# A change to a kernel

A Trainium2 kernel in raw Bass. Each change is traced through the code before it is run; then its result is given, and at the end why.

## The inputs

The reference program's inputs, by name, type and shape:

~~~text
x: float32 [8, 256, 128]
ctx_1024: float32 [8, 1601, 128]
itok_BxSx64_0_2047: int32 [8, 256, 64]
L0_xattn_Wq: float32 [128, 128]
L0_xattn_bq: float32 [128]
L0_xattn_Wkv: float32 [128, 256]
L0_xattn_bkv: float32 [256]
L0_xattn_Wo: float32 [128, 128]
L0_xattn_bo: float32 [128]
L0_ffn_w1: float32 [8, 352, 128]
L0_ffn_w2: float32 [8, 128, 352]
L0_ffn_w3: float32 [8, 352, 128]
L0_ffn_new_w1: float32 [1, 352, 128]
L0_ffn_new_w2: float32 [1, 128, 352]
L0_ffn_new_w3: float32 [1, 352, 128]
L0_ffn_gate_weight: float32 [8, 128]
L0_ffn_new_gate_weight: float32 [1, 128]
L0_ffn_gate_bias: float32 [1]
L1_xattn_W_q: float32 [128, 128]
L1_xattn_W_kv_down: float32 [128, 128]
L1_xattn_W_kv_up: float32 [256, 128]
L1_xattn_W_out: float32 [128, 128]
L1_ffn_gate_w: float32 [8, 128]
L1_ffn_w_gate: float32 [8, 128, 176]
L1_ffn_w_up: float32 [8, 128, 176]
L1_ffn_w_down: float32 [8, 176, 128]
L1_ffn_sw_gate: float32 [128, 176]
L1_ffn_sw_up: float32 [128, 176]
L1_ffn_sw_down: float32 [176, 128]
L1_ffn_shared_gate_w: float32 [1, 128]
~~~

## The kernel

This version passes the check below. Parts that the changes do not touch are left out, as marked.

~~~python
import numpy as np
import concourse.bass as bass
from concourse import mybir
from contextlib import ExitStack
P = 128
NB, NQ, D = 8, 256, 128
NS = NQ // P
NK = 1601
NK1 = 256
NIDX = 64
H, HD = 16, 8
NP = H // 2
SLOT = 64
KC = (NK + P - 1) // P
KLAST = NK - (KC - 1) * P
KC1 = NK1 // P
V1 = HD + 1
QPART = (0, 1, 2, 0, 1, 0)
KPART = (0, 0, 0, 1, 1, 2)
NT = len(QPART)
KROWS = NT * HD
MROWS = KROWS + 3
SCALE = float(HD) ** -0.5
EPS = 1e-5
NE = 9
# ... lines 26 to 28 left out
NEG = -1e30
CWP = 32
CWR = 2 * CWP + NE
NPS = 6
NHV = 6
QD = 32
TWO_ONES = float(np.array([1.0, 1.0], np.float32).view(np.uint16)[1::2].copy().view(np.float32)[0])
NM = 4
KM = (NK + NM - 1) // NM
MMAX = 512
def rows(c, total):
    return min(P, total - c * P)
def build(nc, x, ctx_in, itok, Wq, bq, Wkv, bkv, Wo, bo, w1, w2, w3, nw1, nw2, nw3, gw, ngw, gb,
          Wq1, Wd1, Wu1, Wout1, gw1, wg, wu, wd, swg, swu, swd, sgw, out):
    f32, bf16, i32, u32 = mybir.dt.float32, mybir.dt.bfloat16, mybir.dt.int32, mybir.dt.uint32
    ALU, ACT, AX = mybir.AluOpType, mybir.ActivationFunctionType, mybir.AxisListType.X
    k_parts = nc.dram_tensor("k_parts", [3, P, NK], bf16, kind="Internal").ap()
    k1_parts = nc.dram_tensor("k1_parts", [3, P, NK1], bf16, kind="Internal").ap()
    with ExitStack() as es:
        def sb(name, shape, dt=f32):
            return es.enter_context(nc.sbuf_tensor(name, shape, dt))
        def psum(name, width):
            return es.enter_context(nc.psum_tensor(name, [P, width], f32))
# ... lines 52 to 61 left out
        sel = [sb("sel0", [CWR, F0], bf16), sb("sel1", [CWR, F1], bf16)]
        sq_nat = sb("sq_nat", [P, 5, P])
        ident, identb = sb("ident", [P, P]), sb("identb", [P, P], bf16)
        iota_i, iota_f, iotab = sb("iota_i", [P, P], i32), sb("iota_f", [P, P]), sb("iotab", [P, P], bf16)
        comb = sb("comb", [P, 2 * V1])
# ... lines 67 to 73 left out
        kf, kres = big[:, 0:NK], big[:, 1602:1602 + NK]
        kpart = [big[:, 3204 + 802 * t:3204 + 802 * (t + 1)].bitcast(bf16)[:, 0:NK] for t in range(3)]
        w1_nat = big[:, 0:NC0 * P].rearrange("p (c d) -> p c d", d=P)
        w3_nat = big[:, 4096:4096 + NC0 * P].rearrange("p (c d) -> p c d", d=P)
        kst = sb("kst", [P, NP, NK + 1], bf16)
        w2_nat = kst[:, :, :].rearrange("p a k -> p (a k)").bitcast(f32)[:, 0:F0]
        k1st = sb("k1st", [P, NP, NK1], bf16)
        vaug, v1aug = sb("vaug", [P, KC, H, V1]), sb("v1aug", [P, KC1, H, V1])
        ctx_sb, ctxT = sb("ctx_sb", [P, KC, D]), sb("ctxT", [P, NK])
        cT = sb("cT", [P, NK1])
        kpart1 = [sb(f"kpart1_{t}", [P, NK1], bf16)[:, :] for t in range(3)]
        qs, qres = sb("qs", [P, NS, H, HD]), sb("qres", [P, NS, H, HD])
        qst = sb("qst", [P, NS, H, SLOT], bf16)
        qa = sb("qa", [P, NP, NS, P], bf16)
        qb = sb("qb", [P, 2, 2, NQ], bf16)
        mx = sb("mx", [P, 2, NS, 2, NM])
        mx1 = sb("mx1", [P, NP, 2, NS])
        nm, nmr = sb("nm", [P, 2, NS, 2]), sb("nmr", [P, NS, 2])
        probs = sb("probs", [P, NPS, 512])
        kf1, kres1 = probs[:, 2, 0:NK1], probs[:, 2, NK1:2 * NK1]
        oT = sb("oT", [P, NQ])
        raw = sb("raw", [P, NS, H, V1])
        att, attT = sb("att", [P, NS, H, HD]), sb("attT", [P, NQ])
        rec = sb("rec", [P, NS, H])
        idx_i, idx_f = sb("idx_i", [P, NS, NIDX], i32), sb("idx_f", [P, NS, NIDX])
        idx_t, idx_hi, idx_lo = (sb(n, [P, P]) for n in ("idx_t", "idx_hi", "idx_lo"))
        idx_c = sb("idx_c", [P, P, 2], bf16)
        cntT = sb("cntT", [P, KC1, NQ])
        maskT, maskq = sb("maskT", [P, KC1, NQ], bf16), sb("maskq", [P, NS, NK1], bf16)
        lz, le, ls = sb("lz", [P, NS, NE]), sb("le", [P, NS, NE]), sb("ls", [P, NS, NE])
        lneg, lsum, lrec = sb("lneg", [P, NS]), sb("lsum", [P, NS]), sb("lrec", [P, NS])
# ... lines 105 to 110 left out
        th, gt, hu = (big[:, 5632 + 768 * k:5632 + 768 * (k + 1)].rearrange("p (n q) -> p n q", q=NQ) for k in range(3))
        hid = probs[:, 0:2, :].rearrange("p a (b q) -> p (a b) q", b=2)
        a0, a1 = psum("a0", 1024), psum("a1", 1024)
        bs = [psum(f"b{k}", 512) for k in range(3)]
        ob = psum("ob", 512)
        quarter = [a0[:, 0:512], a0[:, 512:1024], a1[:, 0:512], a1[:, 512:1024]]
        gu_bank = quarter[0:3]
        cb_bank = bs[0:2]
        cnt_bank = [bs[1], ob]
        side_bank = [bs[2][:, :], quarter[3]]
        bsb = [b[:, :].bitcast(bf16) for b in bs]
        all_bank = [(bs[2][:, :].bitcast(bf16), quarter[3].bitcast(bf16)), (bsb[0], bsb[1])]
        norm_bank, q_bank = [quarter[3], quarter[0]], [bs[2][:, :], quarter[2]]
        first_sem = [None]
        def sem(name):
            s = es.enter_context(nc.semaphore(name))
            if first_sem[0] is None:
                first_sem[0] = s.num
            last_sem[0] = s.num
            return s
# ... lines 131 to 134 left out
        q_psum, qst_ready, all_psum, all_read = (sem(n) for n in ("q_psum", "qst_ready", "all_psum", "all_read"))
# ... lines 136 to 138 left out
        pair_ready, pair_read, m1_ready = sem("pair_ready"), sem("pair_read"), sem("m1_ready")
        b1_ready, b1_read, pv1_done, oT1_ready = (sem(n) for n in ("b1_ready", "b1_read", "pv1_done", "oT1_ready"))
# ... lines 141 to 158 left out
        def meet(eng, k):
            eng.drain().then_inc(met, 1)
            eng.wait_ge(go[k], 1)
            eng.sem_clear(go[k])
        class Steps:
            def __init__(self, eng, s):
                self.eng, self.s, self.n = eng, s, 0
            def do(self, ins):
                self.n += 1
                ins.then_inc(self.s, 1)
            def wait(self):
                self.eng.wait_ge(self.s, self.n)
            def link(self, ins):
                self.do(ins)
                self.wait()
# ... lines 174 to 190 left out
        def _(sp):
            def load_x(b):
                sp.dma_start(xs[0][:, :, :], x[b].rearrange("a (s p) d -> p (a s) d", p=P)).then_inc(x_in, 16)
                sp.dma_start(idx_i[:, :, :], itok[b].rearrange("a (s p) k -> p (a s) k", p=P)).then_inc(idx_in, 16)
            def load_ctx(b):
                sp.dma_start(ctx_sb[:, 0:KC - 1, :],
                             ctx_in[b, 0:(KC - 1) * P, :].rearrange("a (c p) d -> p (a c) d", p=P)).then_inc(ctx_in_s, 16)
                sp.dma_start(ctx_sb[0:KLAST, KC - 1, :],
                             ctx_in[b, (KC - 1) * P:NK, :].rearrange("a k d -> (a k) d")).then_inc(ctx_in_s, 16)
            def spread(parts, scratch, dst, done, filled, ready):
                for t in range(3):
# ... lines 202 to 205 left out
                    for hh in range(2):
                        for term in range(NT):
                            if KPART[term] == t:
                                r = SLOT * hh + HD * term
                                sp.dma_start(dst[r:r + HD, :, 0:src.shape[3]], src[hh]).then_inc(filled, 16)
            sp.dma_start(w1_nat[:, 0:22, :], w1.rearrange("e i d -> (e i) d").rearrange("(c p) d -> p c d", p=P)).then_inc(w_in, 16)
            sp.dma_start(w1_nat[:, 22:24, :], nw1[0, 0:256, :].rearrange("(c p) d -> p c d", p=P)).then_inc(w_in, 16)
# ... lines 213 to 217 left out
            sp.dma_start(w2_nat[:, 8 * I0:F0], nw2[0]).then_inc(w_in, 16)
            sp.dma_start(sq_nat[:, 0, :], Wq1).then_inc(w_in, 16)
            sp.dma_start(sq_nat[:, 1, :], Wd1).then_inc(w_in, 16)
            sp.dma_start(sq_nat[:, 2:4, :], Wu1.rearrange("(c p) d -> p c d", p=P)).then_inc(w_in, 16)
            sp.dma_start(sq_nat[:, 4, :], Wout1).then_inc(w_in, 16)
            for k, (a, b) in enumerate(((gw, ngw), (gw1, sgw))):
                sp.dma_start(gT_nat[k][0:8, :], a).then_inc(w_in, 16)
# ... lines 225 to 260 left out
            with sp.Fori(0, NB) as i:
# ... lines 262 to 272 left out
                sp.wait_ge(att_done, 2)
                spread(kpart1, k1_parts, k1st, kw1_done, k1st_in, kp1_ready)
                sp.wait_ge(x_ready, 4)
                sp.dma_start(out[bass.ds(i, 1)].rearrange("a (s p) d -> p (a s) d", p=P), xs[4][:, :, :]).then_inc(out_stored, 16)
                close()
            sp.wait_ge(out_stored, 16)
        NH0 = NP * NS * NM
        PARTS = NS * NM
        NG = (KC + 1) // 2
        NX, NX1 = NP * KC, NP * KC1
        Q_AT, O_AT, C_AT = KC - 3, 1, 5
        CTX = 2
        START, LEAD, LAG = 10, 12, 3
        fills0 = [("q", 0)]
        for x in range(NX):
            p, c = divmod(x, KC)
            fills0.append(("e", x))
            if c == C_AT and p >= 1:
                fills0.append(("c", p - 1))
            if c == Q_AT and p + 1 < NP:
                fills0.append(("q", p + 1))
        fills0.append(("c", NP - 1))
        fills1 = [("q", 0)]
        for p in range(NP):
            fills1 += [("e", 2 * p), ("e", 2 * p + 1)]
            if p + 1 < NP:
                fills1.append(("q", p + 1))
            if p >= 2:
                fills1.append(("c", p - 2))
        fills1 += [("c", NP - 2), ("c", NP - 1)]
        COUNT = (20, 36, 96, 108)
        fill0, fill1 = ({f: n for n, f in enumerate(fills)} for fills in (fills0, fills1))
        def group(x):
            return NG * (x // KC) + x % KC // 2
        def pair_rows(x):
            return probs[:, x % NPS, :].rearrange("p (h q) -> p h q", h=2)
        @block.tensor
        def _(pe):
            def keep_clock(n):
                for _ in range(n):
                    pe.matmul(quarter[1], identb[:, :], identb[:, :].unsqueeze(1).to_broadcast([P, 4, P]), start=True, stop=True)
            def norm_T(n, last):
                pe.wait_ge(ln_ready, n)
                for s in range(NS):
                    m = pe.transpose(norm_bank[not last][:, s * P:(s + 1) * P], xn[:, s, :], ident[:, :])
                m.then_inc(xT_psum, 1)
            def project(n, src, w, last):
                pe.wait_ge(xT_ready, n)
                for s in range(NS):
                    m = pe.matmul(q_bank[not last][:, s * P:(s + 1) * P], src[:, s * P:(s + 1) * P], w, start=True, stop=True)
                m.then_inc(q_psum, 1)
            def all_queries(n, layer):
                pe.wait_ge(qst_ready, n)
                for half in range(2):
                    for k in range(8):
                        p, s = divmod(half * 8 + k, NS)
                        m = pe.transpose(all_bank[layer][half][:, k * P:(k + 1) * P],
                                         qst[:, s, 2 * p:2 * p + 2, :].rearrange("p h r -> p (h r)"), identb[:, :])
                    m.then_inc(all_psum, 1)
            def index_T():
                pe.wait_ge(idxf_ready, 1)
                pe.transpose(quarter[3][:, NQ:NQ + P], idx_f[:, :, :].rearrange("p s k -> p (s k)"), ident[:, :]).then_inc(idxT_psum, 1)
            def pair_queries(p, e, ready, b_rdy, b_rd):
                pe.wait_ge(ready, p + 1)
                if e >= 3:
                    pe.wait_ge(b_rd, e - 2)
                for s in range(NS):
                    m = pe.transpose(bsb[e % 3][:, s * P:(s + 1) * P],
                                     qst[:, s, 2 * p:2 * p + 2, :].rearrange("p h r -> p (h r)"), identb[:, :])
                m.then_inc(b_rdy, 1)
            def attend_T(layer):
                pe.wait_ge(at_ready, layer + 1)
                for s in range(NS):
                    m = pe.transpose(quarter[0][:, s * P:(s + 1) * P], att[:, s, :, :].rearrange("p h d -> p (h d)"), ident[:, :])
                m.then_inc(atT_psum, 1)
            def attend_out(layer, w):
                pe.wait_ge(atT_ready, layer + 1)
                for s in range(NS):
                    m = pe.matmul(quarter[2][:, s * P:(s + 1) * P], attT[:, s * P:(s + 1) * P], w, start=True, stop=True)
                m.then_inc(o_psum, 1)
            def max_part(k):
# ... lines 354 to 362 left out
                m.then_inc(part_ready, 1)
            def combine(p, e, o_rdy, b_rdy, b_rd):
                pe.wait_ge(o_rdy, p + 1)
                pe.wait_ge(b_rd, e - 2)
                for s in range(NS):
                    m = pe.matmul(bs[e % 3][:, s * 2 * V1:(s + 1) * 2 * V1], oT[:, s * P:(s + 1) * P], comb[:, :],
                                  start=True, stop=True)
                m.then_inc(b_rdy, 1)
# ... lines 371 to 396 left out
                def parts(upto):
                    while done[0] < min(upto, NH0):
                        max_part(done[0])
                        done[0] += 1
# ... lines 401 to 421 left out
            def context_T(g):
                if g == 3:
                    pe.wait_ge(ctxT_ready, 1)
                for c in range(4 * g, min(4 * g + 4, KC)):
                    kn = rows(c, NK)
                    m = pe.transpose(bs[g % 3][:, (c % 4) * P:(c % 4) * P + kn], ctx_sb[0:kn, c, :], ident[0:kn, 0:kn])
                m.then_inc(ctxT_psum, 1)
            def count(q0, q1):
                if q0 == 0:
                    pe.wait_ge(onehot_ready, NP)
                    pe.wait_ge(onehotv_ready, NP)
                    pe.wait_ge(b_read, len(fills0))
                for q in range(q0, q1):
                    for s in range(NS):
                        cnt = cnt_bank[s][:, 0:P * KC1].rearrange("p (q c) -> p q c", c=KC1)
                        m = pe.matmul(cnt[:, q, :], onehot[s * NIDX:(s + 1) * NIDX, q, :], idx_c[s * NIDX:(s + 1) * NIDX, q, :],
                                      start=True, stop=True)
                if q1 == P:
                    m.then_inc(cnt_psum, 1)
            def mask_T():
                pe.wait_ge(x_ready, 2)
                for n in range(NS * KC1):
                    s, c = divmod(n, KC1)
                    m = pe.transpose(ob[:, :].bitcast(bf16)[:, n * P:(n + 1) * P], maskT[:, c, s * P:(s + 1) * P], identb[:, :])
                m.then_inc(maskq_psum, 1)
            def attention1():
                pe.wait_ge(maskq_ready, 1)
                pe.wait_ge(side_act, 8)
                def max_pair(p):
                    bank = (a0, a1)[p % 2]
                    if p % 4 == 0:
                        pe.wait_ge(all_read, p // 4 + 1)
                    if p >= 2:
                        pe.wait_ge(pair_read, p - 1)
                    for hh in range(2):
                        o = SLOT * hh
                        cols = bank[:, hh * 512:(hh + 1) * 512].rearrange("p (s k) -> p s k", s=NS)
                        for s in range(NS):
                            pe.matmul(cols[:, s, :], identb[:, :], maskq[:, s, :], start=True, stop=False)
                            m = pe.matmul(cols[:, s, :], qa[o:o + SLOT, p, s, :], k1st[o:o + SLOT, p, :], start=False, stop=True)
                    m.then_inc(pair_ready, 1)
                def scores1(x):
                    e = fill1["e", x]
                    p, c = divmod(x, KC1)
                    if c == 0:
                        pe.wait_ge(b1_read, fill1["q", p] + 1)
                    if e >= 3:
                        pe.wait_ge(b1_read, e - 2)
                    pe.matmul(bs[e % 3][:, :], identb[:, :], maskT[:, c, :].unsqueeze(1).to_broadcast([P, 2, NQ]), start=True, stop=False)
                    pe.matmul(bs[e % 3][:, :], k1st[:, p, c * P:(c + 1) * P], qb[:, p % 2, :, :].rearrange("p h q -> p (h q)"),
                              start=False, stop=True).then_inc(b1_ready, 1)
                def weigh1(p):
                    pe.wait_ge(mulv, p + 1)
                    pe.wait_ge(mulp, p + 1)
                    if p >= 1:
                        pe.wait_ge(oT1_ready, p)
                    for c in range(KC1):
                        for hh in range(2):
                            q = QD * (2 * hh + c)
                            m = pe.matmul(ob[q:q + V1, 0:NQ], v1aug[:, c, 2 * p + hh, :],
                                          probs[:, (KC1 * p + c) % NPS, hh * NQ:(hh + 1) * NQ],
                                          start=True, stop=True, tile_position=(0, q))
                    m.then_inc(pv1_done, 1)
                max_pair(0)
                max_pair(1)
                for kind, n in fills1:
                    if kind == "q":
                        pair_queries(n, fill1[kind, n], m1_ready, b1_ready, b1_read)
                        if n == 0:
                            max_pair(2)
                        if n >= 2:
                            weigh1(n - 2)
                    elif kind == "e":
                        scores1(n)
                        if n % 2 == 1 and n // 2 + 3 < NP:
                            max_pair(n // 2 + 3)
                        if n == NX1 - 1:
                            weigh1(NP - 2)
                    else:
                        if n == NP - 1:
                            weigh1(NP - 1)
                        combine(n, fill1[kind, n], oT1_ready, b1_ready, b1_read)
                pe.drain().then_inc(att_done, 1)
            def next_keys(g):
                if g == 0:
                    pe.wait_ge(ctxT_ready, 4)
                if g >= 2:
                    pe.wait_ge(side_act, g - 1)
                n = min(MMAX, NK - g * MMAX)
                pe.matmul(side_bank[g % 2][:, 0:n], wkv_sb[:, 0:D], ctxT[:, g * MMAX:g * MMAX + n],
                          start=True, stop=True).then_inc(side_psum, 1)
            def next_values(g0, g1):
                for g in range(g0, g1):
                    pe.wait_ge(side_act, g + 3)
                    for c in range(4 * g, min(4 * g + 4, KC)):
                        kn = rows(c, NK)
                        m = pe.matmul(side_bank[g % 2][0:kn, (c % 4) * P:(c % 4 + 1) * P], ctxT[:, c * P:c * P + kn], wkv_sb[:, D:2 * D],
                                      start=True, stop=True)
                    m.then_inc(side_psum, 1)
            def next_latent1():
                pe.wait_ge(side_act, 8)
                pe.matmul(side_bank[0][:, 0:NK1], wd1T[:, :], ctxT[:, 0:NK1], start=True, stop=True).then_inc(side1_psum, 1)
            def next_keys1():
                pe.wait_ge(side1_act, 1)
                pe.matmul(side_bank[1][:, 0:NK1], wu1T[:, 0:D], cT[:, :], start=True, stop=True).then_inc(side1_psum, 1)
                for c in range(KC1):
                    m = pe.matmul(side_bank[0][:, c * P:(c + 1) * P], cT[:, c * P:(c + 1) * P], wu1T[:, D:2 * D], start=True, stop=True)
                m.then_inc(side1_psum, 1)
            def experts(l):
# ... lines 531 to 533 left out
                for s in range(NS):
                    m = pe.matmul(bs[0][:, s * NE:(s + 1) * NE], xnT[:, s * P:(s + 1) * P], gT[l][:, :], start=True, stop=True)
                m.then_inc(gate_psum[l], 1)
                if l == 0:
                    count(COUNT[3], P)
                def gate_up(c):
                    if c >= 3:
                        pe.wait_ge(hu_done[l], c - 2)
                    n = rows(c, ftot)
                    pe.matmul(gu_bank[c % 3][0:n, 0:NQ], wga[:, c * P:c * P + n], xnT[:, :], start=True, stop=True)
                    pe.matmul(gu_bank[c % 3][0:n, NQ:2 * NQ], wua[:, c * P:c * P + n], xnT[:, :], start=True, stop=True).then_inc(gu_ready[l], 1)
                def weights(c):
                    if c >= 2:
                        pe.wait_ge(hid_ready[l], c - 1)
                    n = rows(c, ftot)
                    pe.matmul(cb_bank[c % 2][0:n, 0:NQ], sel[l][:, c * P:c * P + n], cwT[:, :], start=True, stop=True).then_inc(cb_ready[l], 1)
                def down(c):
                    pe.wait_ge(hid_ready[l], c + 1)
                    n = rows(c, ftot)
                    for s in range(NS):
                        m = pe.matmul(ob[:, s * P:(s + 1) * P], hid[0:n, c % 4, s * P:(s + 1) * P], wda[0:n, c, :],
                                      start=(c == 0 and s == 0), stop=(c == nch - 1), skip_group_check=True)
                    m.then_inc(down_done[l], 1)
# ... lines 557 to 615 left out
            with pe.Fori(0, NB):
# ... lines 617 to 627 left out
                next_values(2, 4)
                norm_T(2, False)
                keep_clock(2)
                project(2, xnT, wq1T[:, :], False)
                keep_clock(8)
                all_queries(1, 1)
# ... lines 634 to 641 left out
                keep_clock(10)
                norm_T(3, False)
                keep_clock(2)
                experts(1)
                meet(pe, 0)
        @block.scalar
        def _(act):
            def copy(o, i):
                return act.activation(o, i, ACT.Copy)
            def all_queries(n, layer):
                for half in range(2):
                    act.wait_ge(all_psum, n + half + 1)
                    copy(qa[:, 4 * half:4 * half + 4, :, :].rearrange("p a s q -> p (a s q)"), all_bank[layer][half]).then_inc(all_read, 1)
            def pair_queries(p, e, b_rdy, b_rd):
                act.wait_ge(b_rdy, e + 1)
                act.activation(qb[0:SLOT, p % 2, 0, :], bsb[e % 3][0:SLOT, 0:NQ], ACT.Copy)
                copy(qb[SLOT:P, p % 2, 1, :], bsb[e % 3][SLOT:P, 0:NQ]).then_inc(b_rd, 1)
            def evacuate(p, pv, o_rdy, count):
                act.wait_ge(pv, count)
                copy(oT[:, :], ob[:, 0:NQ]).then_inc(o_rdy, 1)
            def combined(p, e, b_rdy, b_rd):
                act.wait_ge(b_rdy, e + 1)
                copy(raw[:, :, 2 * p:2 * p + 2, :].rearrange("p s h d -> p s (h d)"),
                     bs[e % 3][:, 0:NS * 2 * V1].rearrange("p (s n) -> p s n", s=NS)).then_inc(b_rd, 1)
            def attention0():
                for kind, n in fills0:
                    e = fill0[kind, n]
                    if kind == "q":
                        pair_queries(n, e, b_ready, b_read)
                    elif kind == "c":
                        if n == NP - 1:
                            evacuate(n, pv_done, oT_ready, NG * NP)
                        combined(n, e, b_ready, b_read)
                    else:
                        act.wait_ge(b_ready, e + 1)
                        if n >= NPS:
                            act.wait_ge(pv_done, group(n - NPS) + 1)
                        p, c = divmod(n, KC)
                        kn = rows(c, NK)
                        act.activation(probs[0:kn, n % NPS, :], bs[e % 3][0:kn, :], ACT.Exp).then_inc(b_read, 1)
                        if c == O_AT and p >= 1:
                            evacuate(p - 1, pv_done, oT_ready, NG * p)
            def attention1():
                all_queries(0, 1)
                for kind, n in fills1:
                    e = fill1[kind, n]
                    if kind == "q":
                        pair_queries(n, e, b1_ready, b1_read)
                    elif kind == "c":
                        if n >= NP - 2:
                            evacuate(n, pv1_done, oT1_ready, n + 1)
                        combined(n, e, b1_ready, b1_read)
                    else:
                        act.wait_ge(b1_ready, e + 1)
                        if n >= NPS:
                            act.wait_ge(pv1_done, (n - NPS) // 2 + 1)
                        act.activation(probs[:, n % NPS, :], bs[e % 3][:, :], ACT.Exp).then_inc(b1_read, 1)
                        if n % 2 == 0 and n >= 4:
                            evacuate(n // 2 - 2, pv1_done, oT1_ready, n // 2 - 1)
            def next_context():
                for g in range(4):
                    n = min(MMAX, NK - g * MMAX)
                    act.wait_ge(ctxT_psum, g + 1)
                    copy(ctxT[:, g * MMAX:g * MMAX + n], bs[g % 3][:, 0:n]).then_inc(ctxT_ready, 1)
            def next_keys(g):
                n = min(MMAX, NK - g * MMAX)
                act.wait_ge(side_psum, g + 1)
                act.activation(kf[:, g * MMAX:g * MMAX + n], side_bank[g % 2][:, 0:n], ACT.Identity,
                               bias=bk_col[:, 0:1]).then_inc(side_act, 1)
            def key_part(g):
                n = min(MMAX, NK - g * MMAX)
                act.wait_ge(side_act, g + 1)
                m = copy(kpart[0][:, g * MMAX:g * MMAX + n], kf[:, g * MMAX:g * MMAX + n])
                if g == 3:
                    m.then_inc(kp_ready, 1)
            def next_values():
                for g in range(4):
                    act.wait_ge(side_psum, g + 5)
                    nc_ = min(4, KC - 4 * g)
                    kn = rows(4 * g, NK)
                    copy(vaug[0:kn, 4 * g:4 * g + nc_, :, 0:HD],
                         side_bank[g % 2][0:kn, 0:nc_ * P].rearrange("p (c h d) -> p c h d", c=nc_, h=H)).then_inc(side_act, 1)
            def next_keys1():
                act.wait_ge(side1_psum, 1)
                copy(cT[:, :], side_bank[0][:, 0:NK1]).then_inc(side1_act, 1)
                act.wait_ge(side1_psum, 2)
                copy(kf1, side_bank[1][:, 0:NK1]).then_inc(side1_act, 1)
                act.wait_ge(side1_act, 2)
                copy(kpart1[0], kf1).then_inc(kp1_ready, 1)
                act.wait_ge(side1_psum, 3)
                copy(v1aug[:, :, :, 0:HD], side_bank[0][:, 0:NK1].rearrange("p (c h d) -> p c h d", c=KC1, h=H)).then_inc(side1_act, 1)
            def experts(l):
                nch, ftot = ((NC0, F0), (NC1, F1))[l]
                act.wait_ge(lz_ready[l], 1)
                act.activation(le[:, :, :], lz[:, :, :], ACT.Exp).then_inc(le_ready[l], 1)
                for c in range(nch):
                    n = rows(c, ftot)
# ... lines 739 to 746 left out
            for l in range(2):
                act.wait_ge(sel_part, l + 1)
                for t in (1, 2):
                    copy(sel[l][CWP * t:CWP * t + NE, :], sel[l][0:NE, :]).then_inc(sel_done, 1)
            for g, (dst, srcs) in enumerate(stages):
                if g % 2 == 1:
                    act.wait_ge(stage_psum, g + 1)
                    np_, w = dst.shape
                    copy(dst, quarter[g % 4][0:np_, 0:w]).then_inc(stage_act, 1)
            act.wait_ge(w2_in, 16 * 15)
            act.wait_ge(stage_psum, len(stages))
# ... lines 758 to 778 left out
        def _(dve):
            def norm_stats(src, st):
                for s in range(NS):
                    st.do(dve.bn_stats(stats[:, s, :], src[:, s, :]))
                st.wait()
                for s in range(NS):
                    st.do(dve.bn_aggr(mv[:, s, :], stats[:, s, :]))
                st.wait()
                dve.tensor_scalar(veps[:, :, :], mv[:, :, 1:2], EPS, None, ALU.add).then_inc(mv_ready, 1)
            def norm_apply(n, src):
                dve.wait_ge(rstd_ready, n)
                for s in range(NS):
                    m = dve.tensor_scalar(xn[:, s, :], src[:, s, :], mv[:, s, 0:1], rstd[:, s, :], ALU.subtract, ALU.mult)
                m.then_inc(ln_ready, 1)
            def norm_T(n, dst, last):
                dve.wait_ge(xT_psum, n)
                if last:
                    dve.wait_ge(idxT_psum, 1)
                    dve.tensor_copy(idx_t[:, :], quarter[3][:, NQ:NQ + P]).then_inc(idxt_ready, 1)
                dve.tensor_copy(dst, norm_bank[not last][:, 0:NQ]).then_inc(xT_ready, 1)
# ... lines 799 to 817 left out
            def high_parts(st):
                st.link(dve.tensor_copy(qst[:, :, :, 0:8], qs[:, :, :, :]))
                return dve.tensor_tensor(qres[:, :, :, :], qs[:, :, :, :], qst[:, :, :, 0:8], ALU.subtract)
            def low_parts(st):
                st.link(dve.tensor_copy(qst[:, :, :, 8:16], qres[:, :, :, :]))
                st.do(dve.tensor_tensor(qst[:, :, :, 16:24], qres[:, :, :, :], qst[:, :, :, 8:16], ALU.subtract))
                st.do(dve.tensor_copy(qst[:, :, :, 24:40], qst[:, :, :, 0:16]))
                dve.tensor_copy(qst[:, :, :, 40:48], qst[:, :, :, 0:8]).then_inc(qst_ready, 1)
            def normalise(layer, h0, h1, st):
                dve.wait_ge((b_read, b1_read)[layer], (fill0, fill1)[layer]["c", h1 // 2 - 1] + 1)
                st.link(dve.reciprocal(rec[:, :, h0:h1], raw[:, :, h0:h1, HD]))
                return dve.tensor_tensor(att[:, :, h0:h1, :], raw[:, :, h0:h1, 0:HD],
                                         rec[:, :, h0:h1].unsqueeze(3).to_broadcast([P, NS, h1 - h0, HD]), ALU.mult)
# ... lines 831 to 838 left out
            def attention0():
                def join(p):
                    dve.wait_ge(part_read, PARTS * (p + 1))
                    if p >= 2:
                        dve.wait_ge(m_ready, p - 1)
                    dve.tensor_reduce(nm[:, p % 2, :, :].rearrange("p s h -> p (s h)"), mx[:, p % 2, :, :, :].rearrange("p s h j -> p (s h) j"),
                                      AX, ALU.min).then_inc(nm_ready, 1)
                for k in range(NH0):
                    u, j = divmod(k, NM)
                    p, s = divmod(u, NS)
                    dve.wait_ge(part_ready, k + 1)
                    if k % PARTS == 0 and p >= 2:
                        dve.wait_ge(nm_ready, p - 1)
                    n = min(KM, NK - j * KM)
                    dve.tensor_reduce(mx[:, p % 2, s, :, j], (a0, a1)[k % 2][:, :].rearrange("p (h k) -> p h k", h=2)[:, :, 0:n], AX, ALU.max,
                                      negate=True).then_inc(part_read, 1)
                    if k % PARTS == PARTS - 1:
                        join(p)
                    if k % PARTS < NHV:
                        q = 16 * p + k % PARTS
                        m = dve.tensor_scalar(onehot[:, q, :], iotab[:, :], idx_lo[:, q:q + 1], None, ALU.is_equal)
                        if k % PARTS == NHV - 1:
                            m.then_inc(onehotv_ready, 1)
            def attention1(st):
                for p in range(NP + 2):
                    if p < NP:
                        dve.wait_ge(pair_ready, p + 1)
                        dve.tensor_reduce(mx1[:, p, :, :].rearrange("p h s -> p (h s)"), (a0, a1)[p % 2][:, :].rearrange("p (n k) -> p n k", k=NK1),
                                          AX, ALU.max, negate=True).then_inc(pair_read, 1)
                    if p >= 2:
                        x = KC1 * (p - 2)
                        dve.wait_ge(b1_read, fill1["e", x] + 1)
                        dve.tensor_tensor(pair_rows(x), pair_rows(x), cntT[:, 0, :].unsqueeze(1).to_broadcast([P, 2, NQ]),
                                          ALU.mult).then_inc(mulv, 1)
            def routing(l, st):
                dve.wait_ge(gate_psum[l], 1)
                g = bs[0][:, 0:NS * NE].rearrange("p (s e) -> p s e", s=NS)
                if l == 0:
                    st.link(dve.tensor_tensor(ls[:, :, :], g, gb_bc[:, :].unsqueeze(1).to_broadcast([P, NS, NE]), ALU.add))
                    dve.tensor_scalar(lz[:, :, :], ls[:, :, :], -1.0, None, ALU.mult).then_inc(lz_ready[l], 1)
                    dve.wait_ge(le_ready[l], 1)
                    st.link(dve.tensor_scalar(lz[:, :, :], le[:, :, :], 1.0, None, ALU.add))
                    st.link(dve.reciprocal(ls[:, :, :], lz[:, :, :]))
                else:
                    st.link(dve.tensor_reduce(lneg[:, :], g[:, :, 0:8], AX, ALU.max, negate=True))
                    dve.tensor_tensor(lz[:, :, 0:8], g[:, :, 0:8], lneg[:, :].unsqueeze(2).to_broadcast([P, NS, 8]), ALU.add)
                    dve.tensor_scalar(lz[:, :, 8:9], g[:, :, 8:9], -1.0, None, ALU.mult).then_inc(lz_ready[l], 1)
                    dve.wait_ge(le_ready[l], 1)
                    st.link(dve.tensor_reduce(lsum[:, :], le[:, :, 0:8], AX, ALU.add))
                    st.link(dve.reciprocal(lrec[:, :], lsum[:, :]))
                    st.link(dve.tensor_tensor(ls[:, :, 0:8], le[:, :, 0:8], lrec[:, :].unsqueeze(2).to_broadcast([P, NS, 8]), ALU.mult))
                    st.do(dve.tensor_scalar(lz[:, :, 8:9], le[:, :, 8:9], 1.0, 2.0, ALU.add, ALU.mult))
                n = (NE, 8)[l]
                for s in range(NS):
                    st.do(dve.max(top[:, s, :], ls[:, s, 0:n]))
                st.wait()
                for s in range(NS):
                    st.do(dve.max_index(topi[:, s, :], top[:, s, :], ls[:, s, 0:n]))
                st.do(dve.scalar_tensor_tensor(out=wden[:, :], in0=top[:, :, 0], scalar=(1e-20, 0.0)[l], in1=top[:, :, 1],
                                               op0=ALU.add, op1=ALU.add))
                st.wait()
                st.do(dve.tensor_copy(topf[:, :, :], topi[:, :, 0:2]))
                st.link(dve.reciprocal(wrec[:, :], wden[:, :]))
                st.do(dve.scalar_tensor_tensor(out=wtop[:, :, :], in0=top[:, :, 0:2], scalar=0.5, in1=wrec[:, :].unsqueeze(2).to_broadcast([P, NS, 2]),
                                               op0=ALU.mult, op1=ALU.mult))
                st.link(dve.tensor_tensor(pick[:, :, :, 0:n].rearrange("p s t e -> p (s t) e"), iota_f[:, 0:n].unsqueeze(1).to_broadcast([P, 2 * NS, n]),
                                          topf[:, :, :].rearrange("p s t -> p (s t)").unsqueeze(2).to_broadcast([P, 2 * NS, n]), ALU.is_equal))
                st.link(dve.tensor_tensor(pick[:, :, :, 0:n].rearrange("p s t e -> p (s t) e"), pick[:, :, :, 0:n].rearrange("p s t e -> p (s t) e"),
                                          wtop[:, :, :].rearrange("p s t -> p (s t)").unsqueeze(2).to_broadcast([P, 2 * NS, n]), ALU.mult))
                st.do(dve.tensor_tensor(cw[:, :, 0:n], pick[:, :, 0, 0:n], pick[:, :, 1, 0:n], ALU.add))
                if l == 1:
                    st.do(dve.reciprocal(cw[:, :, 8:9], lz[:, :, 8:9]))
                st.wait()
                st.link(dve.tensor_copy(cwp[:, :, 0:NE], cw[:, :, :]))
                st.link(dve.tensor_tensor(cwr[:, :, :], cw[:, :, :], cwp[:, :, 0:NE], ALU.subtract))
                st.link(dve.tensor_copy(cwp[:, :, CWP:CWP + NE], cwr[:, :, :]))
                dve.tensor_tensor(cwp[:, :, 2 * CWP:2 * CWP + NE], cwr[:, :, :], cwp[:, :, CWP:CWP + NE], ALU.subtract).then_inc(cwp_ready[l], 1)
            def take_counts(st):
                dve.wait_ge(cnt_psum, 1)
                for s in range(NS):
                    st.do(dve.tensor_copy(cntT[:, :, s * P:(s + 1) * P].rearrange("p c q -> p q c"),
                                          cnt_bank[s][:, 0:P * KC1].rearrange("p (q c) -> p q c", c=KC1)))
                st.wait()
                dve.tensor_scalar(maskT[:, :, :], cntT[:, :, :], 0.0, NEG, ALU.is_equal, ALU.mult).then_inc(cnt_ready, 1)
            def experts(l, xin, xout, st):
                nch, ftot = ((NC0, F0), (NC1, F1))[l]
# ... lines 925 to 927 left out
                def hidden(c):
                    n = rows(c, ftot)
                    dve.wait_ge(hu_done[l], c + 1)
                    dve.wait_ge(cb_ready[l], c + 1)
                    if c >= 4:
                        dve.wait_ge(down_done[l], c - 3)
                    dve.tensor_tensor(hid[0:n, c % 4, :], hu[0:n, c % 3, :], cb_bank[c % 2][0:n, 0:NQ], ALU.mult).then_inc(hid_ready[l], 1)
                for c in range(nch):
# ... lines 936 to 940 left out
                    if c == 0:
                        dve.wait_ge(cwT_psum[l], 1)
                        dve.tensor_copy(cwT[:, :], bsb[0][0:CWR, 0:NQ]).then_inc(cwT_ready[l], 1)
                    if c >= 1:
                        hidden(c - 1)
# ... lines 946 to 977 left out
            dve.memset(cwp[:, :, :], 0.0).then_inc(pre_dve, 1)
            dve.memset(qb[:, :, :, :], 0.0).then_inc(pre_dve, 1)
            dve.memset(neg_half[:, :, :], -0.5).then_inc(pre_dve, 1)
            dve.memset(ob[:, :], 0.0).then_inc(pre_dve, 1)
            dve.wait_ge(w2_in, 16 * 15)
            dve.tensor_copy(xn[:, 0, :], bv_col[:, 0:1].to_broadcast([P, P])).then_inc(pre_bv, 1)
            dve.wait_ge(pre_dve, 8)
            st.do(dve.tensor_scalar(bqs[:, :], bqs[:, :], SCALE, None, ALU.mult))
# ... lines 986 to 991 left out
            dve.memset(kst[:, :, :].rearrange("p a k -> p (a k)").bitcast(f32), TWO_ONES).then_inc(kst_one, 1)
            dve.memset(k1st[:, :, :].rearrange("p a k -> p (a k)").bitcast(f32), TWO_ONES).then_inc(kst_one, 1)
            norm_T(1, attT[:, :], True)
            scale_queries(1, 0, st)
# ... lines 996 to 1016 left out
        def _(pool):
            def rstd_of(n):
                pool.wait_ge(mv_ready, n)
                pool.tensor_tensor(rstd[:, :, :], veps[:, :, :], neg_half[:, :, :], ALU.pow).then_inc(rstd_ready, 1)
            def next_x():
                pool.wait_ge(idx_in, 16)
                pool.tensor_copy(idx_f[:, :, :], idx_i[:, :, :]).then_inc(idxf_ready, 1)
                pool.wait_ge(x_in, 16)
                st.link(pool.tensor_tensor(x0b[:, :, :], xs[0][:, :, :], bo_bc[:, :].unsqueeze(1).to_broadcast([P, NS, D]), ALU.add))
            def next_indices():
                pool.wait_ge(idxt_ready, 1)
                st.link(pool.tensor_scalar(idx_hi[:, :], idx_t[:, :], float(P), None, ALU.is_ge))
                st.link(pool.tensor_copy(idx_c[:, :, 1], idx_hi[:, :]))
                st.link(pool.tensor_scalar(idx_c[:, :, 0], idx_t[:, :], float(P), None, ALU.is_lt))
                st.link(pool.tensor_scalar(idx_hi[:, :], idx_hi[:, :], float(P), None, ALU.mult))
                st.link(pool.tensor_tensor(idx_lo[:, :], idx_t[:, :], idx_hi[:, :], ALU.subtract))
            def low_parts():
                pool.wait_ge(qres_ready, 1)
                st.link(pool.tensor_copy(qst[:, :, :, 8:16], qres[:, :, :, :]))
                st.link(pool.tensor_tensor(qst[:, :, :, 16:24], qres[:, :, :, :], qst[:, :, :, 8:16], ALU.subtract))
                st.link(pool.tensor_copy(qst[:, :, :, 24:40], qst[:, :, :, 0:16]))
                pool.tensor_copy(qst[:, :, :, 40:48], qst[:, :, :, 0:8]).then_inc(qst_ready, 1)
            def max_parts(src, p, ready, st):
                def col(t):
                    return qst[:, :, 2 * p:2 * p + 2, KROWS + t]
                st.link(pool.tensor_copy(col(0), src))
                st.link(pool.tensor_tensor(nmr[:, :, :], src, col(0), ALU.subtract))
                st.link(pool.tensor_copy(col(1), nmr[:, :, :]))
                pool.tensor_tensor(col(2), nmr[:, :, :], col(1), ALU.subtract).then_inc(ready, 1)
                pool.wait_ge(ready, p + 1)
            def attention0(st):
                for p in range(NP):
                    pool.wait_ge(nm_ready, p + 1)
                    max_parts(nm[:, p % 2, :, :], p, m_ready, st)
                    for q in range(16 * p + NHV, 16 * p + 16):
                        m = pool.tensor_scalar(onehot[:, q, :], iotab[:, :], idx_lo[:, q:q + 1], None, ALU.is_equal)
                    m.then_inc(onehot_ready, 1)
            def attention1(st):
                for p in range(NP + 1):
                    if p < NP:
                        pool.wait_ge(pair_read, p + 1)
                        max_parts(mx1[:, p, :, :].rearrange("p h s -> p s h"), p, m1_ready, st)
                    if p >= 1:
                        x = KC1 * (p - 1) + 1
                        pool.wait_ge(b1_read, fill1["e", x] + 1)
                        pool.tensor_tensor(pair_rows(x), pair_rows(x), cntT[:, 1, :].unsqueeze(1).to_broadcast([P, 2, NQ]),
                                           ALU.mult).then_inc(mulp, 1)
            def split(src, res, parts, ready, res_ready):
                pool.wait_ge(ready, 1)
                pool.tensor_tensor(res, src, parts[0], ALU.subtract).then_inc(res_ready, 1)
                pool.wait_ge(res_ready, 1)
                pool.tensor_copy(parts[1], res).then_inc(ready, 1)
                pool.wait_ge(ready, 2)
                pool.tensor_tensor(parts[2], res, parts[1], ALU.subtract).then_inc(ready, 1)
                pool.wait_ge(ready, 3)
            def next_keys():
                split(kf, kres, kpart, kp_ready, kres_ready)
            def next_keys1():
                split(kf1, kres1, kpart1, kp1_ready, kres1_ready)
            st = Steps(pool, pool_step)
            st.do(pool.memset(ident[:, :], 0.0))
            st.do(pool.memset(identb[:, :], 0.0))
            st.do(pool.iota(iota_i[:, :], pattern=[[1, P]], base=0, channel_multiplier=0))
            st.wait()
            pool.affine_select(out=ident[:, :], in_=ident[:, :], compare_op=ALU.not_equal, fill=1.0, base=0,
                               pattern=[[-1, P]], channel_multiplier=1).then_inc(const_ready, 1)
            pool.affine_select(out=identb[:, :], in_=identb[:, :], compare_op=ALU.not_equal, fill=1.0, base=0,
                               pattern=[[-1, P]], channel_multiplier=1).then_inc(const_ready, 1)
            st.do(pool.tensor_copy(iota_f[:, :], iota_i[:, :]))
# ... lines 1086 to 1122 left out
_INS = ['x', 'ctx_1024', 'itok_BxSx64_0_2047', 'L0_xattn_Wq', 'L0_xattn_bq', 'L0_xattn_Wkv', 'L0_xattn_bkv', 'L0_xattn_Wo',
# ... lines 1124 to 1127 left out
def kernel(**inputs):
# ... lines 1129 to 1133 left out
    for name in _INS:
        a = _np.ascontiguousarray(inputs[name])
        arrays[f"in_{name}"] = a
        args.append(nc.dram_tensor(f"in_{name}", a.shape, mybir.dt.from_np(a.dtype), kind="ExternalInput").ap())
    args.append(nc.dram_tensor("out_0", (NB, NQ, D), mybir.dt.float32, kind="ExternalOutput").ap())
# ... lines 1139 to 1142 left out
~~~

## The check

Each version is built for the chip and then run in the instruction-level simulator with its race detector on. The run must end, and the outputs must be finite and agree with the reference within bounds. A version can fail by a data race, a semaphore race, a deadlock, NaN or inf, wrong values, a read of memory that it has not written, or a refusal by the build. The simulator fills memory that was never written with NaN and refuses most reads of bytes that still belong to an earlier tile.

## Change 1, to the kernel above

~~~diff
--- before.py
+++ after.py
@@ -86,6 +86,7 @@
         qst = sb("qst", [P, NS, H, SLOT], bf16)
         qa = sb("qa", [P, NP, NS, P], bf16)
         qb = sb("qb", [P, 2, 2, NQ], bf16)
+        qp = sq_nat[:, 0:2, :].bitcast(bf16)
         mx = sb("mx", [P, 2, NS, 2, NM])
         mx1 = sb("mx1", [P, NP, 2, NS])
         nm, nmr = sb("nm", [P, 2, NS, 2]), sb("nmr", [P, NS, 2])
@@ -293,19 +294,17 @@
                 fills0.append(("q", p + 1))
         fills0.append(("c", NP - 1))
         fills1 = [("q", 0)]
-        for p in range(NP):
-            fills1 += [("e", 2 * p), ("e", 2 * p + 1)]
+        for p in range(NP + 3):
             if p + 1 < NP:
                 fills1.append(("q", p + 1))
-            if p >= 2:
-                fills1.append(("c", p - 2))
-        fills1 += [("c", NP - 2), ("c", NP - 1)]
+            if p < NP:
+                fills1 += [("e", 2 * p), ("e", 2 * p + 1)]
+            if p >= 3:
+                fills1.append(("c", p - 3))
         COUNT = (20, 36, 96, 108)
         fill0, fill1 = ({f: n for n, f in enumerate(fills)} for fills in (fills0, fills1))
         def group(x):
             return NG * (x // KC) + x % KC // 2
-        def pair_rows(x):
-            return probs[:, x % NPS, :].rearrange("p (h q) -> p h q", h=2)
         @block.tensor
         def _(pe):
             def keep_clock(n):
@@ -454,22 +453,28 @@
                     if p >= 2:
                         pe.wait_ge(pair_read, p - 1)
                     for hh in range(2):
-                        o = SLOT * hh
-                        cols = bank[:, hh * 512:(hh + 1) * 512].rearrange("p (s k) -> p s k", s=NS)
-                        for s in range(NS):
-                            pe.matmul(cols[:, s, :], identb[:, :], maskq[:, s, :], start=True, stop=False)
-                            m = pe.matmul(cols[:, s, :], qa[o:o + SLOT, p, s, :], k1st[o:o + SLOT, p, :], start=False, stop=True)
+                        pe.matmul(bank[:, hh * 512:(hh + 1) * 512], identb[:, :], maskq[:, :, :].rearrange("p s k -> p (s k)"),
+                                  start=True, stop=False, skip_group_check=True)
+                    for s in range(NS):
+                        for hh in range(2):
+                            o = SLOT * hh
+                            cols = bank[:, hh * 512:(hh + 1) * 512].rearrange("p (s k) -> p s k", s=NS)
+                            m = pe.matmul(cols[:, s, :], qa[o:o + SLOT, p, s, :], k1st[o:o + SLOT, p, :], start=False, stop=True,
+                                          skip_group_check=True)
                     m.then_inc(pair_ready, 1)
-                def scores1(x):
-                    e = fill1["e", x]
-                    p, c = divmod(x, KC1)
-                    if c == 0:
-                        pe.wait_ge(b1_read, fill1["q", p] + 1)
-                    if e >= 3:
-                        pe.wait_ge(b1_read, e - 2)
-                    pe.matmul(bs[e % 3][:, :], identb[:, :], maskT[:, c, :].unsqueeze(1).to_broadcast([P, 2, NQ]), start=True, stop=False)
-                    pe.matmul(bs[e % 3][:, :], k1st[:, p, c * P:(c + 1) * P], qb[:, p % 2, :, :].rearrange("p h q -> p (h q)"),
-                              start=False, stop=True).then_inc(b1_ready, 1)
+                def scores1(p):
+                    e = [fill1["e", 2 * p + hh] for hh in range(2)]
+                    pe.wait_ge(b1_read, max(fill1["q", p] + 1, e[1] - 2))
+                    for hh in range(2):
+                        pe.matmul(bs[e[hh] % 3][:, :], identb[:, :], maskT[:, :, :].rearrange("p c q -> p (c q)"),
+                                  start=True, stop=False, skip_group_check=True)
+                    for c in range(KC1):
+                        for hh in range(2):
+                            o = SLOT * hh
+                            m = pe.matmul(bs[e[hh] % 3][:, c * NQ:(c + 1) * NQ], k1st[o:o + SLOT, p, c * P:(c + 1) * P],
+                                          qp[o:o + SLOT, p % 2, :], start=False, stop=True, skip_group_check=True)
+                            if c == KC1 - 1:
+                                m.then_inc(b1_ready, 1)
                 def weigh1(p):
                     pe.wait_ge(mulv, p + 1)
                     pe.wait_ge(mulp, p + 1)
@@ -479,28 +484,24 @@
                         for hh in range(2):
                             q = QD * (2 * hh + c)
                             m = pe.matmul(ob[q:q + V1, 0:NQ], v1aug[:, c, 2 * p + hh, :],
-                                          probs[:, (KC1 * p + c) % NPS, hh * NQ:(hh + 1) * NQ],
+                                          probs[:, (2 * p + hh) % NPS, c * NQ:(c + 1) * NQ],
                                           start=True, stop=True, tile_position=(0, q))
                     m.then_inc(pv1_done, 1)
                 max_pair(0)
                 max_pair(1)
-                for kind, n in fills1:
-                    if kind == "q":
-                        pair_queries(n, fill1[kind, n], m1_ready, b1_ready, b1_read)
-                        if n == 0:
-                            max_pair(2)
-                        if n >= 2:
-                            weigh1(n - 2)
-                    elif kind == "e":
-                        scores1(n)
-                        if n % 2 == 1 and n // 2 + 3 < NP:
-                            max_pair(n // 2 + 3)
-                        if n == NX1 - 1:
-                            weigh1(NP - 2)
-                    else:
-                        if n == NP - 1:
-                            weigh1(NP - 1)
-                        combine(n, fill1[kind, n], oT1_ready, b1_ready, b1_read)
+                pair_queries(0, fill1["q", 0], m1_ready, b1_ready, b1_read)
+                max_pair(2)
+                for p in range(NP + 3):
+                    if p + 1 < NP:
+                        pair_queries(p + 1, fill1["q", p + 1], m1_ready, b1_ready, b1_read)
+                    if p < NP:
+                        scores1(p)
+                    if p >= 3:
+                        combine(p - 3, fill1["c", p - 3], oT1_ready, b1_ready, b1_read)
+                    if p >= 2 and p - 2 < NP:
+                        weigh1(p - 2)
+                    if p + 3 < NP:
+                        max_pair(p + 3)
                 pe.drain().then_inc(att_done, 1)
             def next_keys(g):
                 if g == 0:
@@ -656,6 +657,9 @@
                 act.wait_ge(b_rdy, e + 1)
                 act.activation(qb[0:SLOT, p % 2, 0, :], bsb[e % 3][0:SLOT, 0:NQ], ACT.Copy)
                 copy(qb[SLOT:P, p % 2, 1, :], bsb[e % 3][SLOT:P, 0:NQ]).then_inc(b_rd, 1)
+            def pair_queries1(p, e):
+                act.wait_ge(b1_ready, e + 1)
+                copy(qp[:, p % 2, :], bsb[e % 3][:, 0:NQ]).then_inc(b1_read, 1)
             def evacuate(p, pv, o_rdy, count):
                 act.wait_ge(pv, count)
                 copy(oT[:, :], ob[:, 0:NQ]).then_inc(o_rdy, 1)
@@ -683,21 +687,21 @@
                             evacuate(p - 1, pv_done, oT_ready, NG * p)
             def attention1():
                 all_queries(0, 1)
-                for kind, n in fills1:
-                    e = fill1[kind, n]
-                    if kind == "q":
-                        pair_queries(n, e, b1_ready, b1_read)
-                    elif kind == "c":
-                        if n >= NP - 2:
-                            evacuate(n, pv1_done, oT1_ready, n + 1)
-                        combined(n, e, b1_ready, b1_read)
-                    else:
-                        act.wait_ge(b1_ready, e + 1)
-                        if n >= NPS:
-                            act.wait_ge(pv1_done, (n - NPS) // 2 + 1)
-                        act.activation(probs[:, n % NPS, :], bs[e % 3][:, :], ACT.Exp).then_inc(b1_read, 1)
-                        if n % 2 == 0 and n >= 4:
-                            evacuate(n // 2 - 2, pv1_done, oT1_ready, n // 2 - 1)
+                pair_queries1(0, fill1["q", 0])
+                for p in range(NP + 3):
+                    if p + 1 < NP:
+                        pair_queries1(p + 1, fill1["q", p + 1])
+                    if p < NP:
+                        for n in (2 * p, 2 * p + 1):
+                            e = fill1["e", n]
+                            act.wait_ge(b1_ready, e + 1)
+                            if n >= NPS:
+                                act.wait_ge(pv1_done, (n - NPS) // 2 + 1)
+                            act.activation(probs[:, n % NPS, :], bs[e % 3][:, :], ACT.Exp).then_inc(b1_read, 1)
+                    if p >= 3:
+                        combined(p - 3, fill1["c", p - 3], b1_ready, b1_read)
+                    if p >= 2 and p - 2 < NP:
+                        evacuate(p - 2, pv1_done, oT1_ready, p - 1)
             def next_context():
                 for g in range(4):
                     n = min(MMAX, NK - g * MMAX)
@@ -866,9 +870,9 @@
                         dve.tensor_reduce(mx1[:, p, :, :].rearrange("p h s -> p (h s)"), (a0, a1)[p % 2][:, :].rearrange("p (n k) -> p n k", k=NK1),
                                           AX, ALU.max, negate=True).then_inc(pair_read, 1)
                     if p >= 2:
-                        x = KC1 * (p - 2)
+                        x = 2 * (p - 2)
                         dve.wait_ge(b1_read, fill1["e", x] + 1)
-                        dve.tensor_tensor(pair_rows(x), pair_rows(x), cntT[:, 0, :].unsqueeze(1).to_broadcast([P, 2, NQ]),
+                        dve.tensor_tensor(probs[:, x % NPS, :], probs[:, x % NPS, :], cntT[:, :, :].rearrange("p c q -> p (c q)"),
                                           ALU.mult).then_inc(mulv, 1)
             def routing(l, st):
                 dve.wait_ge(gate_psum[l], 1)
@@ -1057,9 +1061,9 @@
                         pool.wait_ge(pair_read, p + 1)
                         max_parts(mx1[:, p, :, :].rearrange("p h s -> p s h"), p, m1_ready, st)
                     if p >= 1:
-                        x = KC1 * (p - 1) + 1
+                        x = 2 * (p - 1) + 1
                         pool.wait_ge(b1_read, fill1["e", x] + 1)
-                        pool.tensor_tensor(pair_rows(x), pair_rows(x), cntT[:, 1, :].unsqueeze(1).to_broadcast([P, 2, NQ]),
+                        pool.tensor_tensor(probs[:, x % NPS, :], probs[:, x % NPS, :], cntT[:, :, :].rearrange("p c q -> p (c q)"),
                                            ALU.mult).then_inc(mulp, 1)
             def split(src, res, parts, ready, res_ready):
                 pool.wait_ge(ready, 1)
~~~

### Trace

1. Hunks in order.
- `qp = sq_nat[:, 0:2, :].bitcast(bf16)`: a new name over SBUF `sq_nat`, viewed as [128, 2, 256] bf16.
- `fills1`: new order of the b1 entries; `pair_rows` removed.
- `max_pair`: one mask matmul per bank of a0 or a1, then the 64-row products.
- `scores1(p)`: a whole pair; one bank of `bs` per head, with `qp` halves in place of `qb`.
- `weigh1`: `probs` is indexed by head per slot and by chunk per column half.
- PE driver loop: p runs from 0 to 10, with q, scores, combine, weigh and max.
- ACT: `pair_queries1` and a new loop in the matching order.
- DVE and Pool: multiplies over whole slots with the whole of `cntT`.

2. Numbers of `fills1`. q0=0; p=0 gives q1=1, e0=2, e1=3; p=1 gives q2=4, e2=5, e3=6; p=2 gives q3=7, e4=8, e5=9; p=3 gives q4=10, e6=11, e7=12, c0=13. At p=7: e14=26, e15=27, c4=28. Then c5=29, c6=30, c7=31. That is 32 entries, as before. PE and ACT walk the same order: both do q, the two e, then c. `scores1` posts `b1_ready` at c=1 for hh=0 and then hh=1, so e0 precedes e1.

3. `qp`: 2×128 fp32 is 1024 bytes, or 2×256 bf16. Who writes it before the first read? `copy(qp[:, p % 2, :], bsb[e % 3][:, 0:NQ]).then_inc(b1_read, 1)` fills all 128 rows. `scores1(p)` waits `fill1["q", p] + 1`. For rewriting: slot 0 is written by q2 on ACT after `b1_ready` 5. PE posts that after `scores1(0)`, and the Trainium skill's TensorE page has matmuls complete in program order. The old contents are setup weights. The printed setup shows only the loads into `sq_nat`; its use by `stages` is left out.

4. Products. The old code put both heads in `qb`, zero-padded, against 128 rows of `k1st`. The new code contracts rows o to o+64 of both operands, with o=0 or 64. Head 0 writes bank e[0]%3 and head 1 writes bank e[1]%3. Do two row tiles share a bank? For p=0 the banks are 2 and 0; the two entries are always adjacent, so they differ. In `max_pair` the heads use separate 512-column halves, which are separate banks. The PSUM page warns of row tiles in one bank; different banks close this.

5. Accumulation. The mask matmul has `start=True` over all 512 columns of the bank, setting every bit; later products have `start=False` on 256 columns each and add. Mask columns are (c q), matching `c * NQ`; in `max_pair` they are (s k), matching `cols`. Values agree with the former sums.

6. `weigh1`: `probs[:, (2 * p + hh) % NPS, c * NQ:(c + 1) * NQ]` matches Exp slot n=2p+hh. Multiplying by `cntT` flattened (c q) is right for each head. DVE takes even n, Pool odd n. Exp of n=6 waits `pv1_done` 1, which is `weigh1(0)`, the last reader of slot 0. Closed.

7. Can the loops lock? At PE p=3, q4 needs `m1_ready` 5, from Pool iteration 4; Pool's earlier multiply needs e5 of pair 2, already scored at PE p=2. `max_pair(4)`, issued at p=1, feeds it after `pair_read` 3. ACT at p=3 waits `pv1_done` 1, from PE p=2. `combine(0)` needs `oT1_ready` 1, from ACT's `evacuate(0)` at p=2. At p=9, `weigh1(7)` needs `oT1_ready` 7, from ACT p=8; `combine(6)` needs the same. At p=10, `combine(7)` needs 8, from `evacuate(7)` at p=9. No cycle appears. `oT` is rewritten by `evacuate(p-2)` only after ACT has met `combined(p-3)`, posted by the matmul reading it.

8. Bank reuse by entries. `scores1(0)` waits max(1, 1)=1, and entry 3 reuses the bank of entry 0. `scores1(1)` waits max(2, 4)=4, which covers entries 5 and 6. q2 at e=4 waits 2. c5 at e=29 waits 27. Reuse among entries is sound.

9. What held banks 0 and 1 before entry 0? `all_bank[1]` is `(bsb[0], bsb[1])`, and PE `all_queries(1, 1)` fills both halves. ACT reads them at the head of `attention1`: `act.wait_ge(all_psum, n + half + 1)`, then the copy to `qa` with `then_inc(all_read, 1)`. Half 1 is read from bank 1 and only then brings `all_read` to 2.

10. Who writes bank 1 first now? Entry 1 is `pair_queries(1)`. It waits `m1_ready` 2, and `if e >= 3` skips the `b_rd` wait. Formerly entry 1 was e0, and `scores1(0)` at c==0 waited `b1_read` at 1. ACT posts that from q0, after both `all_queries` copies; that wait ordered the reuse.

11. Does some other chain order it? `m1_ready` 2 comes from Pool after `pair_read` 2, from DVE after `pair_ready` 2, from PE's `max_pair(1)`. On PE, `max_pair(0)` waited `all_read` 1, which is half 0 only. `max_pair(2)` adds only `pair_read` 1. The wait for `all_read` 2 belongs to p=4, and `max_pair(4)` is issued at the end of iteration 1, after `pair_queries(1)`. `side_act` 8 and `maskq_ready` precede the layer's pairs; ACT posts nothing after its half-1 copy that PE takes before entry 1. The first such wait is `scores1(0)`, just after the transposes.

12. So PE's transposes into `bs[1]` columns 0 to 255 (bf16) and ACT's read of `all_bank[1][1]` touch the same bytes with no order between them. In time the copy probably ends long before the max-and-split chain, so values would likely stay right. The fault is the missing order, which the PSUM page counts as a bank hazard when the two meet.

13. Bank 0 for contrast: `pair_queries(0)` follows `all_read` 1 through `max_pair(0)`. Bank 2 at e0 follows `b1_read` 1. Only bank 1 is exposed, once per batch.

14. Weighing: arithmetic, slots and progress hold. The one finding is entry 1's write of `bs[1]` against ACT's second `qa` copy, on every schedule unordered by the printed waits. A race report is forecast; wrong values are unlikely.

Verdict before the run: it fails with a data race (chance of passing: 15 in 100).

### Result

The version failed with a data race.

~~~text
PsumBankConflict: PSUM bank conflict (core 0): PE WRITE(b1) and the earlier Activation READ(b1) both use PSUM bank 5, partitions 0-31, and nothing orders them: the earlier instruction is Activation instruction #219 and engine PE is only synchronized with Activation instructions through #218.
Prior Instruction I-2695 : ACT Activation wait:S[all_psum]>=2 out=[dt.bfloat16@qa_set+1024:[[2048, 128], [1, 1024]]] in=[dt.bfloat16@b1_set:[[1024, 128], [1, 1024]], 0, 1, 0] func=ActivationFunctionType.Copy  update:S[all_read]++1
Current Instruction I-1760 :  PE Matmult wait:S[m1_ready]>=2 out=[dt.bfloat16@b1_set:[[1024, 128], [1, 128]]] in=[dt.bfloat16@identb_set:[[128, 128], [1, 128]], dt.bfloat16@qst_set+128:[[2048, 128], [1, 128]]] start_tensor_calc=True stop_tensor_calc=True is_transpose=True tile_size=(128, 128) tile_position=(0, 0) 
~~~

## Trying a fix

Steps 9 to 12 already found this. The PE write I-1760, held only by m1_ready>=2, is entry 1's transpose; Activation #219, I-2695, is the half-1 copy with all_psum>=2, whose all_read increment PE has not awaited. Both use b1, bank 5.

~~~diff
--- before.py
+++ after.py
@@ -492,4 +492,5 @@
                 pair_queries(0, fill1["q", 0], m1_ready, b1_ready, b1_read)
                 max_pair(2)
+                pe.wait_ge(all_read, 2)
                 for p in range(NP + 3):
                     if p + 1 < NP:
~~~

PE now waits for `all_read` 2, posted by the half-1 copy itself, before entry 1 writes `bs[1]`. ACT makes that copy first in `attention1` and needs only `all_psum` 2, posted earlier by PE, so no cycle arises. `max_pair(4)` already waits for the same count. Entries from 3 on have their `b1_read` waits. The remaining risk is a second fault hidden behind this one, likely around the setup reads of `sq_nat` in left-out lines. Chance of passing: 87 in 100.

The patched version passed the check.

The run confirms that a wait for `all_read` 2 cures the missing order; the patched version was not run on a chip. The try's "held only by m1_ready>=2" is too strong: that is the instruction's own wait, while `max_pair(0)` had already made PE wait for `all_read` 1. The try's "ACT makes that copy first" is also wrong: the half-1 copy comes second in `attention1`, after the half-0 copy. That copy needs only `all_psum` 1, so there is still no cycle. The patch gives up only entry 1 running ahead of the half-1 copy. A `b1_read` 1 wait before `pair_queries(1)` would also order it.

## Why change 1 failed

The rule comes from the message, and the PSUM page of the Trainium skill agrees: a TensorE write and a ScalarE read in one bank and quadrant must be ordered. Before the change entry 1 was e0, and `scores1(0)` waited for `b1_read` 1, which ACT posts after both copies. On a chip an overlap raises `PSUM_COLLISION` with wrong data, but the copy has the whole max chain to finish in, so an actual overlap is unsettled.

The trace in hindsight. Steps 9 to 11 decided it, and they hold.

Step 3 left the setup use of `sq_nat` by `stages` open, as those lines are left out. The patched version keeps `qp` there and passes, which settles that doubt for the simulator, along with the accumulation, slot and deadlock doubts of steps 4 to 8. No second fault showed.

To carry over. When entries over rotating PSUM banks are reordered and the first trips skip the reuse wait, find what last held each bank before the rotation and which wait the old first user of that bank carried. Check that the new first user has that wait, or another that orders it after the last use of the bank.
